# A change to a kernel

A Trainium2 kernel in raw Bass. Each change is traced through the code before it is run; then its result is given, and at the end why.

## The inputs

From the reference program:

~~~python
kernel_name = 'mk_early_fusion_d1_tok_img256_r4_9b449a'
~~~

The reference program's inputs, by name, type and shape:

~~~text
x: float32 [128, 64, 64, 1]
txt: float32 [128, 32, 64]
L0_tok_p_w: float32 [3, 32]
L0_tok_p_b: float32 [32]
L0_tok_fw1: float32 [4, 32, 32, 12, 12, 2]
L0_tok_fw2: float32 [4, 32, 32, 12, 12, 2]
L0_tok_w_w: float32 [4, 32, 32]
L0_tok_w_b: float32 [4, 32]
L0_tok_bn_g: float32 [4, 32]
L0_tok_bn_b: float32 [4, 32]
L0_tok_q_w: float32 [32, 1]
L0_tok_q_b: float32 [1]
L0_attn_E: float32 [64, 256]
L0_attn_Dx: float32 [256, 64]
L0_attn_Dy: float32 [256, 64]
L0_ffn_Wr: float32 [64, 8]
L0_ffn_W1s: float32 [64, 256]
L0_ffn_b1s: float32 [256]
L0_ffn_W2s: float32 [256, 64]
L0_ffn_b2s: float32 [64]
L0_ffn_W1p: float32 [8, 64, 256]
L0_ffn_b1p: float32 [8, 256]
L0_ffn_W2p: float32 [8, 256, 64]
L0_ffn_b2p: float32 [8, 64]
~~~

## The kernel

This version passes the check below. Parts that the changes do not touch are left out, as marked.

~~~python
from contextlib import ExitStack
import numpy as np
import concourse.bass as bass
from concourse import mybir
F32 = mybir.dt.float32
ALU = mybir.AluOpType
ACT = mybir.ActivationFunctionType
AX = mybir.AxisListType
P = 128
S = 64
C = 32
G = P // C
PX = S * S
M1 = M2 = 12
KX = 2 * M1
MODES = M1 * M2
HALF = MODES // 2
CH = 512
NCH = PX // CH
NB = 18
# ... lines 21 to 24 left out
ACC = DCZ + 2
# ... lines 26 to 64 left out
        col = 16 * r + 4 * (x % 4) + 2 * (a % 2) + a // 2
# ... lines 66 to 68 left out
        col = 16 * a + 4 * r + x % 4
# ... lines 70 to 98 left out
def at_least(eng, sem, value):
    if isinstance(value, int) and value <= 0:
        return
    eng.wait_ge(sem, value)
def walk(eng, n, body, head=2):
# ... lines 104 to 118 left out
class Semaphores:
    def __init__(self, ctx, nc):
        def sem(name):
            return ctx.enter_context(nc.semaphore(name))
# ... lines 123 to 125 left out
        self.const_in = sem("const_in")
        self.u_in0 = sem("u_in0")
        self.u_in1 = sem("u_in1")
        self.u_in2 = sem("u_in2")
# ... lines 130 to 134 left out
        self.vt_ready = sem("vt_ready")
        self.fy_done = sem("fy_done")
        self.a_ready = sem("a_ready")
        self.t2_done = sem("t2_done")
        self.a2_ready = sem("a2_ready")
        self.fx_done = sem("fx_done")
        self.sp_ready = sem("sp_ready")
        self.sp_out0 = sem("sp_out0")
        self.sp_out1 = sem("sp_out1")
        self.w_in = sem("w_in")
        self.w_tmp = sem("w_tmp")
# ... lines 146 to 151 left out
        self.ix_done = sem("ix_done")
        self.s_ready = sem("s_ready")
        self.tt_done = sem("tt_done")
        self.t_ready = sem("t_ready")
        self.um_done = sem("um_done")
        self.uo_ready = sem("uo_ready")
        self.st_done = sem("st_done")
        self.u_out0 = sem("u_out0")
        self.u_out1 = sem("u_out1")
        self.u_out2 = sem("u_out2")
# ... lines 162 to 178 left out
        self.gm_done = sem("gm_done")
        self.gm_ready = sem("gm_ready")
# ... lines 181 to 216 left out
    def __init__(self, eng, sem, base=0):
        self.eng, self.sem, self.base, self.n = eng, sem, base, 0
# ... lines 219 to 222 left out
def transform_y(nc, K, ps, vt):
    for t in range(2):
        for a in range(4):
            for g in range(G):
                rows = slice(C * a, C * a + C)
                rhs = vt[rows, g, :].rearrange("p (x t c) -> p t x c", t=2, c=C)[:, t]
                ins = nc.tensor.matmul(ps[C * g:C * g + C, a, :], K["dfty"][rows, t, :], rhs, start=(t == 0), stop=(t == 1))
    return ins
def transform_x(nc, K, ps, at):
    for s in range(2):
        for t in range(2):
            for j in range(2):
                for g in range(G):
                    rows = slice(C * g, C * g + C)
                    ins = nc.tensor.matmul(ps[64 * j:64 * j + 64, g, 0:6 * C], K["dftx"][rows, s, t, :],
                                           at[rows, s, :, 16 * t + 6 * j:16 * t + 6 * j + 6],
                                           start=(s == 0 and t == 0), stop=(s == 1 and t == 1))
    return ins
def turn_pixels(nc, vt, px, half, pair):
    def cols(t):
        return t[:, 2 * pair:2 * pair + 2, CH * half:CH * half + CH]
    return nc.vector.transpose(cols(vt), cols(px.rearrange("p (g m) -> p g m", g=G)))
def turn_rows(nc, at, ps, s):
    return nc.vector.transpose(at[:, s], ps[:, 2 * s:2 * s + 2].rearrange("p a (x c) -> p c a x", c=C))
def turn_modes(nc, sp, ps):
    return nc.vector.transpose(sp[:, :, :, :], ps[:, :, 0:6 * C].rearrange("p g (c k) -> p g k c", k=6))
PIECES = 16
def turn_weights(eng, done, K, piece, earlier=None):
    w, tmp, base = K["mixw"], K["mixtmp"], 3 * (piece if earlier is None else earlier)
    k, t = piece // PIECES, piece % PIECES
    rows = slice(64 * k + C, 64 * k + 2 * C)
# ... lines 254 to 269 left out
def image_phase(nc, sems, K, images, isp, fw, d):
    s = sems
    size, folds = C * MODES // PIECES, 2 * C * MODES // CH
    with ExitStack() as ctx:
        px = ctx.enter_context(nc.sbuf_tensor("im_u", [P, PX], F32))
        vt = ctx.enter_context(nc.sbuf_tensor("im_vt", [P, G, 1024], F32))
        at = ctx.enter_context(nc.sbuf_tensor("im_at", [P, 2, C, 32], F32))
        sp = ctx.enter_context(nc.sbuf_tensor("im_sp", [P, G, 6, 32], F32))
# ... lines 278 to 280 left out
        ps = ctx.enter_context(nc.psum_tensor("im_ps", [P, 2, 4, CH], F32))
# ... lines 282 to 402 left out
        rows = slice(C * g, C * g + C)
# ... lines 404 to 407 left out
        rows = slice(C * g, C * g + C)
# ... lines 409 to 439 left out
def mix_vector(nc, dve, s, K, M, first, raw):
    ve = nc.vector
# ... lines 442 to 463 left out
    for n in range(NB):
# ... lines 465 to 485 left out
        if n == 4:
            dve.wait_ge(s.zt_done, 10)
            for x in range(1, M1):
                at = B * ((x - 1) % 4)
# ... lines 490 to 493 left out
def mix_tensor(nc, pe, s, K, M, first):
# ... lines 495 to 502 left out
        pe.nop(nofuse=True)
    else:
        pe.wait_ge(s.wall_in, 64)
        nc.tensor.matmul(zb[0:C, 1, 1, 0:P], K["gacc"][:, :], K["wall"][:, :], start=True, stop=True).then_inc(s.gw_done, 1)
    zw = K["pwbd"][:, :] if first else K["wbd"][:, 1, :]
    for n in range(NB):
# ... lines 509 to 514 left out
        pe.nop(nofuse=True)
        for j in range(2):
            for r in range(2):
                for k in range(2):
                    rows = slice(64 * k + C * r, 64 * k + C * r + C)
                    at = 64 * j + C * r
# ... lines 521 to 525 left out
        pe.nop(nofuse=True)
        for x4 in range(4):
            x = 4 * xq + x4
            for j in range(2):
                for r in range(2):
                    for k in range(2):
                        rows = slice(64 * k, 64 * k + 64)
                        at = 64 * j + C * r
# ... lines 534 to 536 left out
def norm_vector(nc, dve, s, K, B, first, scale_bias, w, t, st, ones, ps):
    ve = nc.vector
    scale, bias = scale_bias
    inv = 1.0 / (B * PX)
    c = Chain(dve, s.n_step)
    c.then(ve.tensor_tensor(w[:, :], K["acc"][:, :], K["wtab"][:, :], ALU.mult))
    c.then(ve.tensor_reduce(t[:, 0:1], w[:, :], AX.X, ALU.add))
    c.then(ve.bn_stats(st[:, 0:6], K["dc"][:, :]))
    c.then(ve.bn_aggr(st[:, 6:8], st[:, 0:6]))
    if first:
        gram, pst = K["gram"], K["pst"]
        c.then(ve.memset(ones[:, :], 1.0))
        c.then(ve.tensor_tensor(t[:, 1:2], gram[:, 3:4], gram[:, 3:4], ALU.mult))
        c.then(ve.scalar_tensor_tensor(out=gram[:, 0:1], in0=t[:, 1:2], scalar=-1.0 / PX, in1=gram[:, 0:1],
                                       op0=ALU.mult, op1=ALU.add))
    dve.sem_inc(s.aggr, 1)
    dve.wait_ge(s.pe_step, 1)
    width = 6 if first else 3
    c.then(ve.tensor_copy(t[:, 2:2 + width], ps[:, 0:width]))
    if first:
        c.then(ve.tensor_tensor(t[:, 9:10], pst[:, 0:1], t[:, 5:6], ALU.mult))
        for q in range(2):
            c.then(ve.tensor_tensor(t[:, 10:11], pst[:, 1 + q:2 + q], t[:, 6 + q:7 + q], ALU.mult))
            c.then(ve.scalar_tensor_tensor(out=t[:, 9:10], in0=t[:, 10:11], scalar=2.0, in1=t[:, 9:10],
                                           op0=ALU.mult, op1=ALU.add))
        c.then(ve.tensor_tensor(t[:, 9:10], t[:, 9:10], pst[:, 0:1], ALU.mult))
        c.then(ve.tensor_tensor(t[:, 2:3], t[:, 2:3], t[:, 9:10], ALU.add))
        for q in range(2):
            c.then(ve.tensor_tensor(t[:, 10:11], pst[:, 1 + q:2 + q], pst[:, 1 + q:2 + q], ALU.mult))
            c.then(ve.tensor_scalar(t[:, 10:11], t[:, 10:11], float(B), None, ALU.mult))
            c.then(ve.tensor_tensor(t[:, 10:11], t[:, 10:11], K["grid_sq"][:, 0:1], ALU.mult))
            c.then(ve.tensor_tensor(t[:, 2:3], t[:, 2:3], t[:, 10:11], ALU.add))
    c.then(ve.tensor_scalar(t[:, 8:9], t[:, 2:3], inv, EPS, ALU.mult, ALU.add))
    c.then(ve.tensor_scalar(t[:, 9:10], t[:, 4:5], 1.0 / PX / PX, None, ALU.mult))
    c.then(ve.tensor_tensor(t[:, 8:9], t[:, 8:9], t[:, 9:10], ALU.add))
    dve.sem_inc(s.aggr, 1)
    dve.wait_ge(s.act_step, 1)
    c.then(ve.reciprocal(t[:, 12:13], t[:, 11:12]))
    c.then(ve.tensor_tensor(scale, t[:, 12:13], K["bn_g"][:, 0:1], ALU.mult))
    c.then(ve.scalar_tensor_tensor(out=t[:, 13:14], in0=t[:, 3:4], scalar=1.0 / PX, in1=K["w_b"][:, 0:1],
                                   op0=ALU.mult, op1=ALU.add))
    c.then(ve.tensor_tensor(t[:, 13:14], K["w_b"][:, 0:1], t[:, 13:14], ALU.subtract))
    c.then(ve.tensor_tensor(t[:, 13:14], t[:, 13:14], scale, ALU.mult))
    c.then(ve.tensor_tensor(bias, K["bn_b"][:, 0:1], t[:, 13:14], ALU.add))
    dve.sem_inc(s.aggr, 1)
def norm_tensor(nc, pe, s, K, first, t, st, ones, ps):
    pe.wait_ge(s.aggr, 1)
    if first:
        nc.tensor.matmul(ps[:, 3:6], ones[:, :], K["gram"][:, 0:3], start=True, stop=True)
    else:
        pe.wait_ge(s.gw_ready, 1)
        nc.tensor.matmul(ps[:, 0:1], K["gw"][:, :], K["one"][:, :], start=True, stop=False)
    nc.tensor.matmul(ps[:, 0:1], K["groupsum"][:, :], t[:, 0:1], start=first, stop=True)
    nc.tensor.matmul(ps[:, 1:3], K["groupsum"][0:C, :], st[:, 6:8], start=True, stop=True).then_inc(s.pe_step, 1)
def inverse_x(nc, K, ps, yt, s):
    for t in range(2):
        for j in range(2):
            for g in range(G):
                rows = slice(64 * j, 64 * j + 64)
                ins = nc.tensor.matmul(ps[C * g:C * g + C, 2 * s + j, 192 * t:192 * t + 192], K["idftx"][rows, t, C * s:C * s + C],
                                       yt[rows, :, g, :], start=True, stop=True)
    return ins
def turn_inverse(nc, st, ps, s):
    return nc.vector.transpose(st[:, s].rearrange("p h c x -> p c h x"),
                               ps[:, 2 * s:2 * s + 2, :].rearrange("p j (m c) -> p c j m", c=C))
def inverse_y(nc, K, ps, st, half):
    for d in range(2):
        for b in range(4):
            for a1 in range(2):
                for g in range(G):
                    rows, col = slice(C * g, C * g + C), 256 * d + S * b
# ... lines 608 to 611 left out
def gram_product(nc, ps, vt):
    for k in range(P):
        block = vt[:, k // 32, C * (k % 32):C * (k % 32) + C]
        ins = nc.tensor.matmul(ps[C * (k % 4):C * (k % 4) + C, :], block, block, start=(k < 4), stop=(k >= P - 4))
    return ins
# ... lines 617 to 622 left out
def layer_phase(nc, sems, tag, K, V, n, images, isp, par, fw, layer, scale_bias, grid_ft):
    s = sems
    first = images is not None
    scale, bias = scale_bias
    with ExitStack() as ctx:
        v = ctx.enter_context(nc.sbuf_tensor(f"p_v{tag}", [P, 3, PX], F32))
        vt = ctx.enter_context(nc.sbuf_tensor(f"p_vt{tag}", [P, G, 1024], F32))
        at = ctx.enter_context(nc.sbuf_tensor(f"p_at{tag}", [P, 2, C, 32], F32))
        sp = ctx.enter_context(nc.sbuf_tensor(f"p_sp{tag}", [P, G, 6, 32], F32))
        st = ctx.enter_context(nc.sbuf_tensor(f"p_t{tag}", [P, 2, 16, C, 2], F32))
        yt = ctx.enter_context(nc.sbuf_tensor(f"p_yt{tag}", [P, 6, G, C], F32))
        ps = ctx.enter_context(nc.psum_tensor(f"p_ps{tag}", [P, 2, 4, CH], F32))
        n_w = ctx.enter_context(nc.sbuf_tensor(f"n_w{tag}", [P, ACC], F32))
# ... lines 636 to 643 stand in the diff
        if first:
            raw = v[:, 1:3].rearrange("p q m -> p (q m)")[:, 0:4 * PB * HALF].rearrange("p (q j b m) -> p q j b m", q=2, j=2, m=HALF)
# ... lines 646 to 671 stand in the diff
                for q in range(2):
                    for k in range(2):
                        for ri in range(2):
                            at = 64 * k + C * ri + 1
                            for j in range(2):
                                eng.dma_start(raw[at:at + 3, q, j], grid_ft[k, ri, :, j].rearrange("p (o m) -> p o m", o=1)
                                              .broadcast_to([3, PB, HALF])).then_inc(s.const_in, 16)
                for p in range(NP):
# ... lines 680 to 682 left out
                    for k in range(2):
                        for ri in range(2):
                            at = 64 * k + C * ri
# ... lines 686 to 700 stand in the diff
            channel_weights(eng, s, K, par, layer + 1, 1, s.next_in)
            eng.wait_ge(s.mix_done, NB)
# ... lines 703 to 715 stand in the diff
                pool.wait_ge(s.sp_ready, i + 1)
                for j in range(2):
                    for k in range(2):
                        nc.gpsimd.tensor_copy(view[64 * k:64 * k + 64, :, j, :, G * i:G * i + G],
                                              sp[64 * j:64 * j + 64, :, :, 16 * k:16 * k + M1].rearrange("p g k x -> p k x g"))\
# ... lines 721 to 724 left out
                if 3 <= i < 3 + PIECES:
                    for piece in range(2 * (i - 3), 2 * (i - 3) + 2):
                        turn_weights(pool, s.w_fix, K, piece)
# ... lines 728 to 734 stand in the diff
                                         bias=bias, scale=scale).then_inc(s.uo_ready, 1)
            mix_scalar(nc, act, s, K, M, first, raw)
            act.wait_ge(s.aggr, 2)
# ... lines 738 to 774 stand in the diff
                    dve.wait_ge(s.gm_ready, i)
                    ve.tensor_tensor(total, total, moments, ALU.add).then_inc(s.gm_ready, 1)
            mix_vector(nc, dve, s, K, M, first, raw)
            dve.wait_ge(s.ev_a, NB)
            dve.wait_ge(s.ev_v, NB)
            spectrum_turn(0)
# ... lines 781 to 861 stand in the diff
    NV = 9
    scale, bias = scale_bias
    with ExitStack() as ctx:
        def sb(name, shape):
            return ctx.enter_context(nc.sbuf_tensor("l_" + name, shape, F32))
        n_w, n_t, n_s, n_1 = sb("nw", [P, ACC]), sb("nt", [P, 16]), sb("ns", [C, 8]), sb("n1", [P, 1])
        w_sp, qs = sb("wsp", [P, C]), sb("qs", [P, 4])
        own, scratch = sb("v", [P, 4, PX]), sb("j", [P, 4 * CH + P])
        ps = ctx.enter_context(nc.psum_tensor("l_ps", [P, 8, CH], F32))
# ... lines 871 to 889 left out
        def _(eng):
            def load(k):
                eng.dma_start(v[k % NV], V[order[k]]).then_inc(arrived(k)[0], 16)
# ... lines 893 to 918 left out
        def _(act):
# ... lines 920 to 927 left out
            for t in range(4):
                cols = slice(3 * B * (t % 2), 3 * B * (t % 2) + 3 * B)
# ... lines 930 to 932 left out
            for j in range(2):
                for r in range(2):
                    for k in range(2):
                        at = 64 * j + KX * r + M1 * k
# ... lines 937 to 945 left out
            for a in range(4):
                for t in range(2):
                    at = 32 * a + M2 * t
# ... lines 949 to 1041 left out
def operator(nc, ctx, sems, d, h_img):
# ... lines 1043 to 1045 left out
    def sb(name, shape, c=ctx):
        return c.enter_context(nc.sbuf_tensor("k_" + name, shape, F32))
    K = {
        "mixw": sb("mixw", [P, C * MODES, 2]), "mixtmp": sb("mixtmp", [P, C * MODES // PIECES]), "xm": sb("xm", [P, (2 * HALF + 8) * B]), "images": B,
        "wbd": sb("wbd", [P, 2, P]), "pwbd": sb("pwbd", [P, P]), "pst": sb("pst", [P, 4]), "gram": sb("gram", [P, 4]),
        "w_b": sb("w_b", [P, 1]), "bn_g": sb("bn_g", [P, 1]), "bn_b": sb("bn_b", [P, 1]),
        "acc": sb("acc", [P, ACC]), "dc": sb("dc", [C, P]),
        "gacc": sb("gacc", [P, C]), "wall": sb("wall", [P, P]), "gw": sb("gw", [C, P]), "one": sb("one", [C, 1]),
# ... lines 1054 to 1056 left out
        K[name] = sb(name, list(d[name].shape))
    K["grid_px"] = d["grid_px"]
    sb_t = sb("scale_bias", [P, 2])
    scale_bias = (sb_t[:, 0:1], sb_t[:, 1:2])
    V = nc.dram_tensor("field", (n, P, PX), F32).ap()
# ... lines 1062 to 1064 left out
    par = {"w_w": d["w_w"], "w_b": d["w_b"], "bn_g": d["bn_g"], "bn_b": d["bn_b"]}
# ... lines 1066 to 1068 left out
    for name, shape in (("lift_mix", [P, P]), ("lift_px", [P, P]), ("lift_st", [P, 4])):
        K[name] = sb(name, shape)
# ... lines 1071 to 1089 left out
    ve = nc.vector
# ... lines 1091 to 1095 left out
    chain.then(ve.scalar_tensor_tensor(out=w[:, 1], in0=w[:, 1], scalar=0.25, in1=w[:, 1], op0=ALU.mult, op1=ALU.mult))
# ... lines 1097 to 1100 left out
def token_norm_phase(nc, sems, W, h_img, txt, d, le_dram):
    s = sems
    h = W["e"]
    T, B, D = h.shape
    halves = (slice(0, B // 2), slice(B // 2, B))
    with ExitStack() as ctx:
# ... lines 1107 to 1111 left out
        ps = ctx.enter_context(nc.psum_tensor("t_ps", [P, 6, P], F32))
# ... lines 1113 to 1132 left out
                nc.tensor.transpose(ps[:, q, :], raw[:, q].rearrange("p h d -> p (h d)"), W["eye"][:, :])
            for q in range(2):
                nc.tensor.transpose(ps[0:D, 2 + q, :], rawy[:, q, :], W["eye"][:, :])
            for q in range(2):
                ins = nc.tensor.transpose(ps[:, 4 + q, 0:D], rawe[:, q, :], W["eye"][0:D, 0:D])
# ... lines 1138 to 1150 left out
        def _(dve):
# ... lines 1152 to 1158 left out
            for half, done in zip(halves, (s.in_a, s.in_b)):
                dve.wait_ge(done, 32)
# ... lines 1161 to 1169 left out
            for g, half in enumerate(halves):
                w1, w2, w3 = (w[:, j, half] for j in (1, 2, 3))
# ... lines 1172 to 1174 left out
                c.then(ve.tensor_tensor(w2, w1, w1, ALU.mult))
                c.then(ve.tensor_tensor(w2, w2, w3, ALU.mult))
                c.then(ve.tensor_scalar(w2, w2, EPS, None, ALU.add))
                dve.sem_inc(s.aggr, 1)
                c.then(ve.tensor_tensor(h[:, half], h[:, half], spread_over(w1, D), ALU.mult))
            for g, half in enumerate(halves):
                dve.wait_ge(s.act_step, 5 + g)
# ... lines 1182 to 1188 stand in the diff
    with ExitStack() as ctx:
        et = ctx.enter_context(nc.sbuf_tensor("up_et", [P, 2, CT], F32))
        row = ctx.enter_context(nc.sbuf_tensor("up_row", [P, n // 2, CT], F32))
        pt = ctx.enter_context(nc.psum_tensor("up_t", [P, 2, CH], F32))
        pu = ctx.enter_context(nc.psum_tensor("up_u", [P, 2, 2, CH], F32))
        pr = ctx.enter_context(nc.psum_tensor("up_r", [P, 2, CH], F32))
# ... lines 1195 to 1200 left out
        def _(pe):
            def turned(i):
                at_least(pe, s.vt_ready, i - 1)
                pe.nop(nofuse=True)
                for r in range(4):
                    at = 8 * i + 2 * r
# ... lines 1207 to 1209 left out
            def products(i):
                pe.wait_ge(s.vt_ready, i + 1)
# ... lines 1212 to 1219 left out
                ins.then_inc(s.fy_done, 1)
            def sums(i):
                pe.wait_ge(s.u_in0, 2 * i + 2)
                pe.wait_ge(s.u_in1, 2 * i + 2)
                at_least(pe, s.sp_ready, i // 2 - 1)
                pe.nop(nofuse=True)
                for q in range(2):
                    for h in range(2):
                        at = 32 * (2 * (i % 2) + h)
                        ins = nc.tensor.matmul(image_pairs(pr[at:at + 32, i // 2 % 2, 0:CT]), W["ones"][:, :], tokens_of(i, h, q),
                                               start=(q == 0), stop=(q == 1))
                ins.then_inc(s.fx_done, 1)
# ... lines 1232 to 1240 left out
        def _(act):
            for i in range(n):
                act.wait_ge(s.fy_done, i + 1)
                for q in range(2):
                    nc.scalar.activation(tokens_of(i, 0, q), image_pairs(pu[:, 0, q, 0:CT]), ACT.Relu).then_inc(s.u_in0, 1)
        @block.vector
        def _(dve):
            ve = nc.vector
            def turned_out(i):
                dve.wait_ge(s.tr_done, i + 1)
                at_least(dve, s.fy_done, i - 1)
                ve.tensor_copy(et[:, i % 2, :], pt[:, i % 2, 0:CT]).then_inc(s.vt_ready, 1)
            def sums_out(j):
                dve.wait_ge(s.fx_done, 2 * j + 2)
                ve.tensor_copy(row[:, j, :], pr[:, j % 2, 0:CT]).then_inc(s.sp_ready, 1)
            turned_out(0)
            for i in range(n):
                if i + 1 < n:
                    turned_out(i + 1)
                dve.wait_ge(s.fy_done, i + 1)
                for q in range(2):
                    ve.tensor_scalar(tokens_of(i, 1, q), image_pairs(pu[:, 1, q, 0:CT]), 0.0, None, ALU.max).then_inc(s.u_in1, 1)
                if i >= 2 and i % 2 == 0:
                    sums_out(i // 2 - 1)
# ... lines 1265 to 1270 stand in the diff
                for h in range(2):
# ... lines 1272 to 1277 stand in the diff
    with ExitStack() as ctx:
        us = ctx.enter_context(nc.sbuf_tensor("d_us", [B, T], F32))
        sg = ctx.enter_context(nc.sbuf_tensor("d_sg", [B, T], F32))
# ... lines 1281 to 1284 left out
        def _(eng):
            eng.dma_start(us[:, :], usum).then_inc(s.in_a, 16)
# ... lines 1287 to 1317 left out
def attention_phase(nc, sems, W, h_img, txt, coef, le_dram, e2t_dram):
    s = sems
    T, B, D = W["e"].shape
    NB = 8
    n, HT, CT = B // NB, 4 * T, NB * T
    READ, VALUE, ROW = (slice(NB * j, NB * j + NB) for j in range(3))
    NORM = 8
    with ExitStack() as ctx:
        def sb(name, shape):
            return ctx.enter_context(nc.sbuf_tensor("at_" + name, shape, F32))
# ... lines 1328 to 1338 left out
        st = sb("st", [T, 3 * NB, 6])
# ... lines 1340 to 1502 left out
                        ins = nc.tensor.transpose(ps_t[q][0:D, T * b:T * b + T], src[:, 4 * q + b, :], W["eye"][0:T, 0:T])
# ... lines 1504 to 1563 left out
                        ins = nc.tensor.matmul(logits[:, 8 * b:8 * b + 8], e2t[:, par, T * b:T * b + T], W["Wr"][:, :],
                                               start=True, stop=True)
# ... lines 1566 to 1569 left out
def gate_phase(nc, sems, W, d, gates):
    s = sems
    T, B, D = W["e"].shape
    E = 8
    with ExitStack() as ctx:
        def sb(name, shape):
            return ctx.enter_context(nc.sbuf_tensor("g_" + name, shape, F32))
        p, q, first, tmp = (sb(x, [T, B, E]) for x in ("p", "q", "first", "tmp"))
# ... lines 1578 to 1625 left out
        def _(dve):
# ... lines 1627 to 1655 left out
            h2 = W["h2"]
            c.then(ve.tensor_tensor(h2[:, :, :], h2[:, :, :],
                                    b2s[:, :].rearrange("p (o d) -> p o d", o=1).broadcast_to([T, B, D]), ALU.add))
            for t in range(B // 16):
                dve.wait_ge(s.tr_done, t + 1)
                at_least(dve, s.fx_done, t - 1)
                ve.tensor_copy(mt[:, t, :], pt[t % 2][:, 0:T]).then_inc(s.vt_ready, 1)
                dve.wait_ge(s.fx_done, t + 1)
                for hh in range(2):
# ... lines 1665 to 1702 stand in the diff
                eng.dma_start(ov[i], res[:, par]).then_inc(o_out[par], 16)
            def body(i, par, r, last):
                at_least(eng, s.fy_done, TILES * (i - 1))
                for half in range(2):
                    eng.dma_start(et[D * half:D * half + D, par, :], e2t_dram[:, bass.ds(CT * i, CT)])\
                        .then_inc(e_in[par], 16)
                at_least(eng, s.t_ready, 2 * E * (i - 1))
                eng.dma_start(mask[:, par], gates.rearrange("(o e) (n b) t -> n o e (b t)", o=1, b=NB)[i]
                              .broadcast_to([P, E, CT])).then_inc(m_in[par], 16)
                if not (isinstance(i, int) and i < 2):
                    store(i - 2, par)
            walk(eng, n, body)
            store(n - 2, 0)
            store(n - 1, 1)
            eng.wait_ge(s.u_out0, 8 * n)
# ... lines 1718 to 1731 stand in the diff
                    act.wait_ge(s.fy_done, t + 1)
                    if j % 2 == 0 and not (isinstance(i, int) and i == 0 and j < 6):
                        act.wait_ge(s.fx_done, (E + 1) * i + j // 2 - 2)
                    nc.scalar.activation(ht[:, j % 6, :], ps_h[(2 * par + j) % 4][:, 0:CT], ACT.Gelu,
                                         bias=b1[:, j // 2, j % 2:j % 2 + 1]).then_inc(s.a_ready, 1)
            walk(act, n, body)
        @block.vector
        def _(dve):
            ve = nc.vector
# ... lines 1741 to 1753 stand in the diff
                for j in range(2, TILES):
                    dve.wait_ge(s.a_ready, TILES * i + j + 1)
                    h = ht[:, j % 6, :]
                    ve.tensor_tensor(h, h, mask[:, par, j // 2 - 1, :], ALU.mult).then_inc(s.t_ready, 1)
# ... lines 1758 to 1766 left out
        def _(pe):
            def hidden(i, par, r, e):
                t = TILES * i + 2 * e
                if e == 0:
# ... lines 1771 to 1796 stand in the diff
                later = not (isinstance(i, int) and i == 0)
                for e in range(E + 1):
                    hidden(i, par, r, e)
                    if e >= 2:
                        outputs(i, par, e - 2)
# ... lines 1802 to 1815 stand in the diff
    T = S + L
    def sb(name, shape, c=ctx):
        return c.enter_context(nc.sbuf_tensor("w_" + name, shape, F32))
    usum = nc.dram_tensor("update_sums", (B, T), F32).ap()
    coef = nc.dram_tensor("state_coefficients", (2, B, T), F32).ap()
    le_dram = nc.dram_tensor("normed_rows", (T, B, D), F32).ap()
    e2t_dram = nc.dram_tensor("expert_inputs", (D, B * T), F32).ap()
# ... lines 1823 to 1828 stand in the diff
            eng.dma_start(W["Wr"][:, :], d["Wr"]).then_inc(sems.const_in, 16)
            eng.dma_start(W["eye"][:, :], d["eye"]).then_inc(sems.const_in, 16)
            eng.wait_ge(sems.const_in, 32)
    end_phase(nc, sems)
    with ExitStack() as c:
        for name, shape in (("DxT", [P, 2 * P]), ("DyT", [D, 2 * P]), ("ET", [P, 2, D]), ("decay", [T, T]), ("ones", [P, 32])):
            W[name] = sb(name, shape, c)
# ... lines 1836 to 1842 stand in the diff
        attention_phase(nc, sems, W, h_img, d["txt"], coef, le_dram, e2t_dram)
# ... lines 1844 to 1850 stand in the diff
    h_img = nc.dram_tensor("image_rows", (B // G, G, PX), F32).ap()
    with ExitStack() as ctx:
        sems = Semaphores(ctx, nc)
        with ExitStack() as c:
# ... lines 1855 to 1865 left out
    B, L, D = inputs["txt"].shape
# ... lines 1867 to 1876 left out
~~~

## The check

Each version is built for the chip and then run in the instruction-level simulator with its race detector on. The run must end, and the outputs must be finite and agree with the reference within bounds. A version can fail by a data race, a semaphore race, a deadlock, NaN or inf, wrong values, a read of memory that it has not written, or a refusal by the build. The simulator fills memory that was never written with NaN and refuses most reads of bytes that still belong to an earlier tile.

## Change 1, to the kernel above

~~~diff
--- before.py
+++ after.py
@@ -636,8 +636,8 @@
         n_t = ctx.enter_context(nc.sbuf_tensor(f"n_t{tag}", [P, 16], F32))
         n_s = ctx.enter_context(nc.sbuf_tensor(f"n_s{tag}", [C, 8], F32))
         n_1 = ctx.enter_context(nc.sbuf_tensor(f"n_1{tag}", [P, P if first else 1], F32))
-        u_in, u_out = [s.u_in0, s.u_in1, s.u_in2], [s.u_out0, s.u_out1, s.u_out2]
-        loads = 8 if first else 1
+        u_in, u_out = [s.u_in0, s.u_in1], [s.u_out0, s.u_out1, s.u_out2, s.u_in2]
+        loads, before = (8, 4) if first else (1, 0)
         view = spectra(K)
         M = mix_buffers(K, ps, vt[:, :, :].rearrange("p g m -> p (g m)"))
         raw, PB = None, K["images"] // NP
@@ -646,26 +646,24 @@
         block = ctx.enter_context(nc.Block())
         @block.sync
         def _(eng):
-            def load(i):
-                b = i % 3
-                if i >= 3:
-                    eng.wait_ge(u_out[b], 128 * (i // 3))
-                    eng.wait_ge(s.vt_ready, 4 * (i - 2))
+            def load(i, half):
+                at_least(eng, s.um_done, 2 * i - 1 + half if i else 0)
                 if first:
                     img = images.rearrange("(n g) (r a b) y -> n g a r (b y)", g=G, r=4, a=4)[i]
                     for g in range(G):
-                        eng.dma_start(v[C * g:C * g + 1, b].rearrange("o (a r m) -> o a r m", a=4, r=4), img[g:g + 1])\
-                            .then_inc(u_in[b], 16)
-                        eng.dma_start(v[C * g + 1:C * g + 4, b], K["grid_px"]).then_inc(u_in[b], 16)
+                        for r in range(2 * half, 2 * half + 2):
+                            eng.dma_start(v[C * g:C * g + 1, 0].rearrange("o (a r m) -> o a r m", a=4, r=4)[:, :, r],
+                                          img[g:g + 1, :, r]).then_inc(u_in[half], 16)
                 else:
-                    eng.dma_start(v[:, b], V[i]).then_inc(u_in[b], 16)
+                    eng.dma_start(v[:, 0].rearrange("p (a m) -> p a m", a=4)[:, :, CH * half:CH * half + CH],
+                                  V[i].rearrange("p (a m) -> p a m", a=4)[:, :, CH * half:CH * half + CH]).then_inc(u_in[half], 16)
             def store(i, half):
-                b = i % 3
+                b = i % 2
                 eng.wait_ge(s.uo_ready, 4 * i + 2 * half + 2)
                 for a in range(4):
                     rows, cols = slice(C * a, C * a + C), slice(CH * half, CH * half + CH)
                     eng.dma_start(V[i].rearrange("(g c) (a m) -> a c g m", g=G, a=4)[a][:, :, cols],
-                                  v[rows, b].rearrange("p (g m) -> p g m", g=G)[:, :, cols]).then_inc(u_out[b], 16)
+                                  v[rows, 1 + b].rearrange("p (g m) -> p g m", g=G)[:, :, cols]).then_inc(u_out[2 * b + half], 16)
             if first:
                 channel_weights(eng, s, K, par, layer, 0, s.w_in)
                 eng.wait_ge(s.s_ready, 3)
@@ -686,15 +684,18 @@
                             eng.dma_start(raw[at:at + 1, p % 2], isp[k, ri:ri + 1, :, PB * p:PB * p + PB])\
                                 .then_inc((s.in_a, s.in_b)[p % 2], 16)
                 mix_parameters(eng, s, K, par, layer)
-                load(0)
+                for half in range(2):
+                    for g in range(G):
+                        eng.dma_start(v[C * g + 1:C * g + 4, 0].rearrange("p (a m) -> p a m", a=4)[:, :, CH * half:CH * half + CH],
+                                      K["grid_px"].rearrange("p (a m) -> p a m", a=4)[:, :, CH * half:CH * half + CH])\
+                            .then_inc(u_in[half], 16)
+                    load(0, half)
                 eng.wait_ge(s.xm_v, NP)
                 eng.wait_ge(s.xm_a, NP)
-                load(1)
-                load(2)
             else:
                 dense_weights(eng, s, K, par, layer)
-                for i in range(3):
-                    load(i)
+                for half in range(2):
+                    load(0, half)
                 mix_parameters(eng, s, K, par, layer)
                 channel_weights(eng, s, K, par, layer, 0, s.w_in)
             eng.wait_ge(s.zed_done, NB)
@@ -703,13 +704,13 @@
             for i in range(n):
                 if i < 4:
                     load_weights(eng, s.mixw_in, K, fw, layer + 1, i)
-                store(i, 0)
-                if 3 <= i + 2 < n:
-                    load(i + 2)
-                store(i, 1)
+                for half in range(2):
+                    if i + 1 < n:
+                        load(i + 1, half)
+                    store(i, half)
             eng.wait_ge(s.next_in, 64)
-            for b in range(3):
-                eng.wait_ge(u_out[b], 128 * len(range(b, n, 3)))
+            for b in range(4):
+                eng.wait_ge(u_out[b], 64 * len(range(b // 2, n, 2)))
         @block.gpsimd
         def _(pool):
             for i in range(n):
@@ -728,7 +729,10 @@
         @block.scalar
         def _(act):
             def evict(i, e, half):
-                field = v[:, i % 3].rearrange("p (g m) -> p g m", g=G)
+                field = v[:, 1 + i % 2].rearrange("p (g m) -> p g m", g=G)
+                if i >= 2:
+                    act.wait_ge(u_out[2 * (i % 2) + half], 64 * (i // 2))
+                    act.wait_ge(s.vt_ready, 4 * (i - 2) + 2 * half + 2)
                 act.wait_ge(s.um_done, 2 * i + half + 1)
                 for q in range(2):
                     nc.scalar.activation(field[:, 2 * q:2 * q + 2, CH * half:CH * half + CH], ps[:, e, 2 * q:2 * q + 2, :], ACT.Relu,
@@ -738,37 +742,37 @@
             nc.scalar.activation(n_t[:, 11:12], n_t[:, 8:9], ACT.Sqrt).then_inc(s.act_step, 1)
             act.wait_ge(s.aggr, 3)
             for i in range(n):
-                evict(i, i % 2, 0)
-                evict(i, 1 - i % 2, 1)
+                evict(i, 0, 0)
+                evict(i, 1, 1)
         @block.vector
         def _(dve):
             ve = nc.vector
             def spectrum_turn(i):
                 at_least(dve, s.ix_done, 2 * i)
                 turn_spectrum(nc, K, yt, i).then_inc(s.yt_ready, 1)
-            def inverse_turn(i, e):
+            def inverse_turn(i):
                 for half in range(2):
                     dve.wait_ge(s.ix_done, 2 * i + half + 1)
                     if i >= 1:
                         dve.wait_ge(s.um_done, 2 * (i - 1) + half + 1)
-                    turn_inverse(nc, st, ps[:, e], half).then_inc(s.t_ready, 1)
-            def rows_turn(i, e):
+                    turn_inverse(nc, st, ps[:, 1], half).then_inc(s.t_ready, 1)
+            def rows_turn(i):
                 dve.wait_ge(s.fy_done, i + 1)
                 at_least(dve, s.fx_done, i)
                 for q in range(2):
-                    turn_rows(nc, at, ps[:, e], q).then_inc(s.a2_ready, 1)
-            def pixels_turn(i, half):
+                    turn_rows(nc, at, ps[:, 0], q).then_inc(s.a2_ready, 1)
+            def pixels_turn(i, half, pair):
                 at_least(dve, s.fy_done, i)
                 at_least(dve, s.gm_done, i)
-                for pair in range(2):
-                    dve.wait_ge(s.uo_ready, 4 * i + 2 * half + pair + 1)
-                    turn_pixels(nc, vt, v[:, i % 3], half, pair).then_inc(s.vt_ready, 1)
-            def modes_turn(i, e):
+                dve.wait_ge(s.uo_ready, 4 * i + 2 * half + pair + 1)
+                turn_pixels(nc, vt, v[:, 1 + i % 2], half, pair).then_inc(s.vt_ready, 1)
+            def modes_turn(i):
                 dve.wait_ge(s.fx_done, i + 1)
                 at_least(dve, s.sx_done, 4 * i)
-                turn_modes(nc, sp, ps[:, e]).then_inc(s.sp_ready, 1)
-            def gram_sum(i, e):
-                moments, total = ps[:, e, 0, 256:256 + C], K["gacc"][:, :]
+                turn_modes(nc, sp, ps[:, 0]).then_inc(s.sp_ready, 1)
+            def gram_sum(i):
+                moments, total = ps[:, 1, 0, 0:C], K["gacc"][:, :]
+                dve.wait_ge(s.gm_done, i + 1)
                 if i == 0:
                     ve.tensor_copy(total, moments).then_inc(s.gm_ready, 1)
                 else:
@@ -781,81 +785,100 @@
             dve.wait_ge(s.zt_done, 2 * NB)
             dve.wait_ge(s.ms_done, 2 * NB)
             dve.wait_ge(s.par_in, 16 * 12)
-            norm_vector(nc, dve, s, K, G * n, first, scale_bias, n_w, n_t, n_s, n_1, ps[:, 1, 0])
-            inverse_turn(0, 0)
+            norm_vector(nc, dve, s, K, G * n, first, scale_bias, n_w, n_t, n_s, n_1, ps[:, 0, 0])
+            inverse_turn(0)
+            spectrum_turn(1)
             for i in range(n + 1):
-                e = i % 2
                 if i >= 1:
-                    pixels_turn(i - 1, 1)
+                    rows_turn(i - 1)
+                    gram_sum(i - 1)
+                if i < n:
+                    pixels_turn(i, 0, 0)
+                if i >= 1:
+                    modes_turn(i - 1)
                 if i + 1 < n:
-                    spectrum_turn(i + 1)
-                if i >= 1:
-                    rows_turn(i - 1, e)
-                if i + 1 < n:
-                    inverse_turn(i + 1, 1 - e)
+                    inverse_turn(i + 1)
                 if i < n:
-                    pixels_turn(i, 0)
-                if i >= 1:
-                    modes_turn(i - 1, e)
-                    gram_sum(i - 1, e)
+                    pixels_turn(i, 0, 1)
+                    pixels_turn(i, 1, 0)
+                    pixels_turn(i, 1, 1)
+                if i + 2 < n:
+                    spectrum_turn(i + 2)
         @block.tensor
         def _(pe):
             depth, weights = (4, K["pwbd"][:, :]) if first else (C, K["wbd"][:, 0, :])
-            def pixels(i, e, half):
-                b = i % 3
-                pe.wait_ge(s.t_ready, 2 * i + 2)
+            def pixels(i, half):
+                e = half
+                pe.wait_ge(u_in[half], 16 * loads * i + 16 * (loads + before))
                 if half == 0:
-                    pe.wait_ge(u_in[b], 16 * loads * (i // 3 + 1))
+                    at_least(pe, s.sp_ready, i - 1)
                 else:
-                    at_least(pe, s.sp_ready, i - 1)
+                    pe.wait_ge(s.t_ready, 2 * i + 2)
                     at_least(pe, s.gm_ready, i - 1)
                 pe.nop(nofuse=True)
                 for a in range(4):
                     for g in range(G):
                         rows, col = slice(C * g, C * g + depth), 1024 * a + CH * half
-                        nc.tensor.matmul(ps[C * a:C * a + C, e, g, :], weights[rows, C * g:C * g + C], v[rows, b, col:col + CH],
+                        nc.tensor.matmul(ps[C * a:C * a + C, e, g, :], weights[rows, C * g:C * g + C], v[rows, 0, col:col + CH],
                                          start=True, stop=False, skip_group_check=True)
+                if half == 0:
+                    pe.wait_ge(s.t_ready, 2 * i + 1)
+                    pe.nop(nofuse=True)
                 inverse_y(nc, K, ps[:, e], st, half).then_inc(s.um_done, 1)
-            def spectrum(i, e):
+            def spectrum(i):
                 pe.wait_ge(s.yt_ready, i + 1)
+                if not (isinstance(i, int) and i == 0):
+                    at_least(pe, s.gm_ready, i - 1)
+                    pe.wait_ge(s.uo_ready, 4 * i)
                 for half in range(2):
-                    if i >= 1:
-                        pe.wait_ge(s.uo_ready, 4 * (i - 1) + 2 + half + 1)
                     pe.nop(nofuse=True)
-                    inverse_x(nc, K, ps[:, e], yt, half).then_inc(s.ix_done, 1)
-            def y_product(i, e):
+                    inverse_x(nc, K, ps[:, 1], yt, half).then_inc(s.ix_done, 1)
+            def y_product(i, more):
                 pe.wait_ge(s.vt_ready, 4 * i + 4)
-                if i + 1 < n:
-                    pe.wait_ge(s.uo_ready, 4 * (i + 1) + 2)
+                if more:
+                    pe.wait_ge(s.uo_ready, 4 * i + 6)
+                else:
+                    pe.wait_ge(s.sp_ready, i)
                 pe.nop(nofuse=True)
-                transform_y(nc, K, ps[:, e], vt).then_inc(s.fy_done, 1)
-            def moments(i, e):
-                pe.wait_ge(s.a2_ready, 2 * i + 1)
+                transform_y(nc, K, ps[:, 0], vt).then_inc(s.fy_done, 1)
+            def moments(i, more):
+                if more:
+                    pe.wait_ge(s.uo_ready, 4 * i + 7)
+                else:
+                    pe.wait_ge(s.gm_ready, i)
                 pe.nop(nofuse=True)
-                gram_product(nc, ps[:, e, 0, 256:256 + C], vt).then_inc(s.gm_done, 1)
-            def x_product(i, e):
+                gram_product(nc, ps[:, 1, 0, 0:C], vt).then_inc(s.gm_done, 1)
+            def x_product(i):
                 pe.wait_ge(s.a2_ready, 2 * i + 2)
                 pe.nop(nofuse=True)
-                transform_x(nc, K, ps[:, e], at).then_inc(s.fx_done, 1)
+                transform_x(nc, K, ps[:, 0], at).then_inc(s.fx_done, 1)
+            def forward(i, more):
+                y_product(i, more)
+                moments(i, more)
+                x_product(i)
             mix_tensor(nc, pe, s, K, M, first)
             pe.wait_ge(s.ms_done, 2 * NB)
             pe.wait_ge(s.zt_done, 2 * NB)
-            spectrum(0, 0)
-            norm_tensor(nc, pe, s, K, first, n_t, n_s, n_1, ps[:, 1, 0])
+            spectrum(0)
+            norm_tensor(nc, pe, s, K, first, n_t, n_s, n_1, ps[:, 0, 0])
             if not first:
                 pe.wait_ge(s.w_in, 64)
-            for i in range(n + 1):
-                e = i % 2
-                if i < n:
-                    pixels(i, e, 0)
-                    pixels(i, 1 - e, 1)
+            pe.wait_ge(s.t_ready, 1)
+            for i in range(2):
+                pixels(i, 0)
+                pixels(i, 1)
                 if i >= 1:
-                    y_product(i - 1, e)
-                if i + 1 < n:
-                    spectrum(i + 1, 1 - e)
-                if i >= 1:
-                    moments(i - 1, e)
-                    x_product(i - 1, e)
+                    forward(i - 1, True)
+                spectrum(i + 1)
+            with pe.Fori(2, n - 1) as i:
+                pixels(i, 0)
+                pixels(i, 1)
+                forward(i - 1, True)
+                spectrum(i + 1)
+            pixels(n - 1, 0)
+            pixels(n - 1, 1)
+            forward(n - 2, True)
+            forward(n - 1, False)
 def last_phase(nc, sems, K, L, V, n, par, layer, scale_bias, d, h_img, project, spread):
     s = sems
     B = G * n
@@ -1182,7 +1205,22 @@
                 c.then(ve.reciprocal(w[:, 3, half], w[:, 5, half]))
                 c.then(ve.tensor_tensor(le[:, half], h[:, half], spread_over(w[:, 3, half], D), ALU.mult))
                 dve.sem_inc(s.aggr, 1)
-def update_phase(nc, sems, W, usum):
+def expert_weights(nc, eng, X, d, done):
+    D = d["Wr"].shape[0]
+    E = X["w1"].shape[1] - 1
+    for half in range(2):
+        rows = slice(D * half, D * half + D)
+        eng.dma_start(X["w1"][rows, 0, :], d["W1s"]).then_inc(done, 16)
+        eng.dma_start(X["w1"][rows, 1:, :], d["W1p"].rearrange("e d f -> d e f")).then_inc(done, 16)
+        eng.dma_start(X["units"][rows, :], d["eye"][0:D, 0:D]).then_inc(done, 16)
+    eng.dma_start(X["w2"][:, 0], d["W2s"].rearrange("(t p) d -> p t d", p=P)).then_inc(done, 16)
+    for e in range(E):
+        eng.dma_start(X["w2"][:, 1 + e], d["W2p"][e].rearrange("(t p) d -> p t d", p=P)).then_inc(done, 16)
+    with nc.allow_non_contiguous_dma("biases to partitions"):
+        eng.dma_start(X["b1"][:, 0, :], d["b1s"].rearrange("(t p) -> p t", p=P)).then_inc(done, 16)
+        eng.dma_start(X["b1"][:, 1:, :].rearrange("p e t -> p (e t)"), d["b1p"].rearrange("e (t p) -> p (e t)", p=P)).then_inc(done, 16)
+    return 16 * (6 + 1 + E + 2)
+def update_phase(nc, sems, W, X, d, usum):
     s = sems
     T, B, D = W["e"].shape
     n, CT = B // 8, 4 * T
@@ -1265,6 +1303,7 @@
             sums_out(n // 2 - 1)
         @block.sync
         def _(eng):
+            loaded = expert_weights(nc, eng, X, d, s.w_in)
             eng.wait_ge(s.sp_ready, n // 2)
             rows = usum.rearrange("(j c r h) t -> c h j r t", c=2, r=4, h=2)
             for c in range(2):
@@ -1272,6 +1311,7 @@
                     at = 32 * (2 * c + h)
                     eng.dma_start(rows[c, h:h + 1], row[at:at + 1].rearrange("p j (r t) -> p j r t", r=4)).then_inc(s.y_out0, 16)
             eng.wait_ge(s.y_out0, 64)
+            eng.wait_ge(s.w_in, loaded)
 def decay_phase(nc, sems, usum, coef):
     s = sems
     B, T = usum.shape
@@ -1665,38 +1705,27 @@
                     rows = h2[:, 16 * t + 8 * hh:16 * t + 8 * hh + 8, :]
                     ve.tensor_tensor(rows, rows, pb[2 * (t % 2) + hh][:, :].rearrange("p (b d) -> p b d", b=8), ALU.add)\
                         .then_inc(s.st_done, 1)
-def expert_phase(nc, sems, W, d, out, e2t_dram, gates):
+def expert_phase(nc, sems, W, X, out, e2t_dram, gates):
     s = sems
     T, B, D = W["e"].shape
     E, NB = 8, 4
     n, CT = B // NB, NB * T
-    F = 2 * P
     TILES = 2 * (E + 1)
     with ExitStack() as ctx:
         def sb(name, shape, dt=F32):
             return ctx.enter_context(nc.sbuf_tensor("x_" + name, shape, dt))
-        w1 = sb("w1", [P, E + 1, F])
-        w2 = sb("w2", [P, E + 1, 2, D])
-        b1 = sb("b1", [P, E + 1, 2])
+        w1, w2, b1, units = X["w1"], X["w2"], X["b1"], X["units"]
         et = sb("et", [P, 2, CT])
         mask = sb("mask", [P, 2, E, CT])
         ht = sb("ht", [P, 6, CT])
         total = sb("total", [P, CT])
-        units = sb("units", [P, D])
         res = sb("res", [T, 2, NB, D])
         ps_h = [ctx.enter_context(nc.psum_tensor(f"x_ph{b}", [P, CH], F32)) for b in range(4)]
-        ps_e = [ctx.enter_context(nc.psum_tensor(f"x_pe{b}", [P, CH], F32)) for b in range(2)]
-        ps_r = ctx.enter_context(nc.psum_tensor("x_pr", [T, CH], F32))
+        ps_e = ctx.enter_context(nc.psum_tensor("x_pe", [P, 2, 2, CH], F32))
         o_out, e_in, m_in = [s.u_out0, s.u_out1], [s.u_in0, s.u_in1], [s.y_in0, s.y_in1]
         block = ctx.enter_context(nc.Block())
         @block.sync
         def _(eng):
-            for half in range(2):
-                rows = slice(D * half, D * half + D)
-                eng.dma_start(w1[rows, 0, :], d["W1s"]).then_inc(s.w_in, 16)
-                eng.dma_start(w1[rows, 1:, :], d["W1p"].rearrange("e d f -> d e f")).then_inc(s.w_in, 16)
-            for half in range(2):
-                eng.dma_start(units[D * half:D * half + D, :], d["eye"][0:D, 0:D]).then_inc(s.const_in, 16)
             ov = out.rearrange("(n b) t d -> n t b d", b=NB)
             def store(i, par):
                 eng.wait_ge(s.uo_ready, i + 1)
@@ -1718,14 +1747,6 @@
             eng.wait_ge(s.u_out1, 8 * n)
         @block.scalar
         def _(act):
-            act.dma_start(w2[:, 0], d["W2s"].rearrange("(t p) d -> p t d", p=P)).then_inc(s.w_tmp, 16)
-            for e in range(E):
-                act.dma_start(w2[:, 1 + e], d["W2p"][e].rearrange("(t p) d -> p t d", p=P)).then_inc(s.w_tmp, 16)
-            with nc.allow_non_contiguous_dma("biases to partitions"):
-                act.dma_start(b1[:, 0, :], d["b1s"].rearrange("(t p) -> p t", p=P)).then_inc(s.w_tmp, 16)
-                act.dma_start(b1[:, 1:, :].rearrange("p e t -> p (e t)"),
-                              d["b1p"].rearrange("e (t p) -> p (e t)", p=P)).then_inc(s.w_tmp, 16)
-            act.wait_ge(s.w_tmp, 16 * 11)
             def body(i, par, r, last):
                 for j in range(TILES):
                     t = TILES * i + j
@@ -1741,13 +1762,16 @@
             def totals(i, par):
                 dve.wait_ge(s.fx_done, (E + 1) * (i + 1))
                 at_least(dve, s.um_done, i)
-                ve.tensor_copy(total[:, :], ps_e[par][:, 0:CT]).then_inc(s.s_ready, 1)
+                ve.tensor_copy(total[:, :], ps_e[:, par, 0, 0:CT]).then_inc(s.tt_done, 1)
+                dve.wait_ge(s.tt_done, i + 1)
+                ve.tensor_tensor(total[:, :], total[:, :], ps_e[:, par, 1, 0:CT], ALU.add).then_inc(s.s_ready, 1)
             def rows(i, par, r):
                 dve.wait_ge(s.um_done, i + 1)
                 if not (isinstance(i, int) and i < 2):
                     dve.wait_ge(o_out[par], 16 * r)
-                ve.tensor_tensor(res[:, par], W["h2"][:, bass.ds(NB * i, NB), :],
-                                 ps_r[:, 0:NB * D].rearrange("p (b d) -> p b d", b=NB), ALU.add).then_inc(s.uo_ready, 1)
+                ve.tensor_tensor(res[:, par].rearrange("p (c b) d -> p c b d", c=2),
+                                 W["h2"][:, bass.ds(NB * i, NB), :].rearrange("p (c b) d -> p c b d", c=2),
+                                 ps_e[0:T, par, :, CT:].rearrange("p c (b d) -> p c b d", d=D), ALU.add).then_inc(s.uo_ready, 1)
             def body(i, par, r, last):
                 dve.wait_ge(m_in[par], 16 * r + 16)
                 later = not (isinstance(i, int) and i == 0)
@@ -1771,26 +1795,32 @@
                     pe.wait_ge(e_in[par], 32 * r + 32)
                 if not (isinstance(i, int) and i == 0 and e < 2):
                     pe.wait_ge(s.a_ready, t - 2)
-                for half in range(2):
-                    rows = slice(D * half, D * half + D)
-                    nc.tensor.matmul(ps_h[(2 * par + 2 * e + half) % 4][:, 0:CT], w1[rows, e, P * half:P * half + P],
-                                     et[rows, par, :], start=True, stop=True).then_inc(s.fy_done, 1)
+                pe.nop(nofuse=True)
+                for c in range(2):
+                    for half in range(2):
+                        rows, at = slice(D * half, D * half + D), P * half + D * c
+                        ins = nc.tensor.matmul(ps_h[(2 * par + 2 * e + half) % 4][D * c:D * c + D, 0:CT], w1[rows, e, at:at + D],
+                                               et[rows, par, :], start=True, stop=True)
+                        if c == 1:
+                            ins.then_inc(s.fy_done, 1)
             def outputs(i, par, e):
                 if e == 0:
                     pe.wait_ge(s.a_ready, TILES * i + 2)
-                    at_least(pe, s.s_ready, i - 1)
+                    at_least(pe, s.uo_ready, i - 1)
                 else:
                     pe.wait_ge(s.t_ready, 2 * E * i + 2 * e)
+                pe.nop(nofuse=True)
                 for half in range(2):
-                    ins = nc.tensor.matmul(ps_e[par][D * half:D * half + D, 0:CT], w2[:, e, half, :],
-                                           ht[:, (2 * e + half) % 6, :], start=(e == 0), stop=(e == E),
-                                           skip_group_check=True)
+                    for c in range(2):
+                        rows = slice(D * c, D * c + D)
+                        ins = nc.tensor.matmul(ps_e[D * half:D * half + D, par, c, 0:CT], w2[rows, e, half, :],
+                                               ht[rows, (2 * e + half) % 6, :], start=(e == 0), stop=(e == E),
+                                               skip_group_check=True)
                 ins.then_inc(s.fx_done, 1)
-            def turn(i):
+            def turn(i, par):
                 pe.wait_ge(s.s_ready, i + 1)
-                at_least(pe, s.uo_ready, i)
                 for b in range(NB):
-                    ins = nc.tensor.matmul(ps_r[:, D * b:D * b + D], total[:, T * b:T * b + T], units[:, :],
+                    ins = nc.tensor.matmul(ps_e[0:T, par, b // 2, CT + D * (b % 2):CT + D * (b % 2) + D], total[:, T * b:T * b + T], units[:, :],
                                            start=True, stop=True)
                 ins.then_inc(s.um_done, 1)
             def body(i, par, r, last):
@@ -1802,14 +1832,11 @@
                     elif later:
                         outputs(i - 1, 1 - par, E + e - 1)
                     if e == 4 and later:
-                        turn(i - 1)
+                        turn(i - 1, 1 - par)
                 if last:
                     outputs(i, par, E - 1)
                     outputs(i, par, E)
-                    turn(i)
-            pe.wait_ge(s.w_tmp, 16 * 11)
-            pe.wait_ge(s.w_in, 64)
-            pe.wait_ge(s.const_in, 32)
+                    turn(i, par)
             walk(pe, n, body)
 def tokens(nc, ctx, sems, d, h_img, out):
     B, L, D = d["txt"].shape
@@ -1823,6 +1850,8 @@
     gates = nc.dram_tensor("expert_weights", (8, B, T), F32).ap()
     W = {"gate": sb("gate", [T, B, 8]), "Wr": sb("Wr", [D, 8]), "eye": sb("eye", [P, P]), "h2": sb("h2", [T, B, D])}
     W["e"] = W["h2"]
+    E, F = d["W1p"].shape[0], d["W1p"].shape[2]
+    X = {"w1": sb("w1", [P, E + 1, F]), "w2": sb("w2", [P, E + 1, 2, D]), "b1": sb("b1", [P, E + 1, 2]), "units": sb("units", [P, D])}
     with nc.Block() as block:
         @block.sync
         def _(eng):
@@ -1836,7 +1865,7 @@
         token_norm_phase(nc, sems, W, h_img, d["txt"], d, le_dram)
         end_phase(nc, sems)
         W["x"] = sb("x", [P, 2, B * T], c)
-        update_phase(nc, sems, W, usum)
+        update_phase(nc, sems, W, X, d, usum)
         end_phase(nc, sems)
         decay_phase(nc, sems, usum, coef)
         end_phase(nc, sems)
@@ -1844,7 +1873,7 @@
         end_phase(nc, sems)
     gate_phase(nc, sems, W, d, gates)
     end_phase(nc, sems)
-    expert_phase(nc, sems, W, d, out, e2t_dram, gates)
+    expert_phase(nc, sems, W, X, out, e2t_dram, gates)
     end_phase(nc, sems)
 def program(nc, d, out):
     B = d["x"].shape[0]
~~~

### Trace

1. Hunks in order.
 - layer_phase sems: `u_in` has two, `u_out` has four (`s.u_in2` joins it), `loads, before`.
 - sync: `v[:, 0]` becomes the input slot, loaded by halves; stores leave from `v[:, 1 + b]`.
 - scalar: `evict` writes `v[:, 1 + i % 2]`, with new waits.
 - vector: fixed PSUM sides (0 for rows and modes, 1 for inverse and gram), gram at `ps[:, 1, 0, 0:C]`, norm in `ps[:, 0, 0]`, new order.
 - tensor: fixed sides, `Fori(2, n - 1)`.
 - update_phase: `expert_weights` prefetch on `s.w_in`.
 - expert_phase: weights from X, `ps_e` `[P, 2, 2, CH]`, 64-wide splits, `tt_done`, `turn` into the tail of `ps_e`.
 - tokens: X allocated.

2. Input loads. In the first layer each half gets 4 grid DMAs and 4*2 image DMAs, 12*16 = 192. The wait at i=0 is `16 * loads * i + 16 * (loads + before)` = 192, and at i=1 it is 320 = 192+128. Otherwise it is 16, 32, ... Shapes: destination `[:, :, r]` is [1,4,256], as is `img[g:g + 1, :, r]`; r 0..1 are columns 0..511 of each 1024, which half 0 of `pixels` reads. Could load(1,0) overwrite v[:,0] early? It waits `2 * i - 1 + half` = 1, which pixels(0,0) gives on its last matmul; matmuls complete in order. Half 1 waits for 2. Closed.

3. Output slots. `evict(2, .., half)` waits `u_out[half]` >= 64, four DMAs of store(0, half), and `vt_ready` >= 2 or 4. The turns run (0,0),(0,1),(1,0),(1,1), so those counts cover that half. `store` waits 4i+2half+2, both q's. Two stores on one `u_out` semaphore are two images apart and evict orders them, so the counts cannot mix. Final wait: 64 per image of that parity. `raw` is in v[:,1:3]; its readers finish before norm_vector and t_ready, which precede the first um_done and so the first evict.

4. PSUM side 0. pixels(i,0) needs modes_turn(i-2): `sp_ready` >= i-1. It also needs evict(i-1,0): spectrum(i), earlier on PE, waited `uo_ready` >= 4i. y_product(i-1) waits 4(i-1)+6 = 4i+2, which is evict(i,0) finished. x_product waits for a2_ready 2i+2, after both row turns. The last trip, `forward(n - 1, False)`, waits sp_ready n-1. norm's bank 0 is read by DVE before inverse_turn(0), and PE holds for `t_ready` 1. No gap remains on this side.

5. PSUM side 1. spectrum(i+1) waits gm_ready i (gram_sum(i-1)) and uo_ready 4(i+1). pixels(i,1) waits t_ready 2i+2. moments(i-1) writes bank 0 of the side after uo_ready 4(i-1)+7 = 4i+3: evict(i,1) q=0 has read banks 0-1; q=1 reads banks 2-3, so there is no collision. gram_sum waits gm_done i+1.

6. Is the early half safe? pixels(i,0) now waits only t_ready 2i+1 before inverse_y. inverse_turn may overwrite st[:,0] on um_done of half 0 alone, an unchanged wait that is right only if half 0 reads st[:,0] only. The `t_ready` increment for half 0 comes first. That is consistent.

7. inverse_turn reads 512 columns a bank while inverse_x writes 384. Are columns 384..511 of side 1 written before image 0, which formerly used side 0? If not, the turn would be a read of memory that it has not written. The mix and image-phase writers are left out, and side 0 formerly depended on leftovers in the same way. The printed lines show no failure, but this stays the least certain spot.

8. Deadlock. PE: spectrum(0), norm, pixels(0), spectrum(1), pixels(1), forward(0), spectrum(2). DVE: inverse_turn(0), spectrum_turn(1), pixels_turn(0,0,0), inverse_turn(1), the rest of the turns, spectrum_turn(2). spectrum(1) needs yt_ready 2 and uo_ready 4: both come without later DVE work, as evict(0) has no vt wait. DVE trip 1: rows_turn(0) needs y_product(0), vt 4 and uo 6; pixels(1) has t_ready 4. moments(0) needs uo 7. inverse_turn(2) needs spectrum(2): yt 3, gm_ready 1, uo 8, all prior. Middle trip i: evict(i) needs vt 4(i-2)+4, from DVE trip i-2, and store(i-2), issued before load(i). Last: i=n-2 ends the loop with spectrum(n-1), and the tail follows. No cycle.

9. vt and at: pixels_turn(i) waits fy_done and gm_done >= i; y_product and moments both read vt. rows_turn waits fx_done i. yt: spectrum_turn(i) waits ix_done 2i. Closed.

10. expert_weights: 6+1+8+2 = 17 DMAs, 272 returned and awaited before the phase ends; X has its own storage. The removed w_tmp, w_in and const_in waits are covered by this wait and end_phase. X grows by 9216+4608+72+256 bytes per partition; the total cannot be formed.

11. Expert hidden: row tile `half` always goes to bank parity half, and c moves the output partitions. The Trainium skill's PSUM page warns that different row tiles must not share a bank at once; here they never do. fy_done rises once per half, after c=1, and the earlier c=0 finished before it. Bank reuse: a_ready >= t-2 frees tiles t-4 and t-3.

12. outputs: row tile c goes to bank (par, c); each half starts its own quadrants once at e=0. Does turn's `start=True` clear an open group? turn(i-1) runs at e=4 in bank 1-par, after outputs(i-1, E) at e=1 and after totals read it (s_ready). outputs(i) accumulates in bank par. outputs(i, 0) waits uo_ready i-1, so rows(i-2) has read the tail of the same par. The tail must be 128 columns for b=2, D=64, so T=96; the split is written for it.

13. totals: one PSUM input per instruction; the second waits tt_done i+1 on the copy, and um_done guards total. rows reads `[0:T, par, :, CT:]` after um_done. uo_ready i-1 needs turn(i-2), in PE body i-1, so no cycle shows.

14. No fault was met. The riskiest access is pixels(i,0) beginning on side 0 before the inverse turn ends, closed by `at_least(pe, s.sp_ready, i - 1)` with the later `pe.wait_ge(s.t_ready, 2 * i + 1)`. The remaining doubts are the unwritten columns of step 7 and the unseen space total. The forecast is a pass.

Verdict before the run: it passes the check (chance of passing: 76 in 100).

### Result

The version passed the check. It also gave the right result on a Trainium2 chip.

## Why change 1 passed

A near version failed with a semaphore race:

~~~text
SemaphoreRace: Activation (I-2161) waits for semaphore $136 u_out0 >= 64, which can be met by SP (I-706) (incremented it to 16), SP (I-707) (incremented it to 32), SP (I-708) (incremented it to 48), SP (I-709) (incremented it to 64) and also by SP (I-720) (incremented it to 80), SP (I-721) (incremented it to 96), SP (I-722) (incremented it to 112), SP (I-723) (incremented it to 128): on hardware the wait may pass after either.
~~~

From that version to this one:

~~~diff
--- before.py
+++ after.py
@@ -637,5 +637,5 @@
         n_s = ctx.enter_context(nc.sbuf_tensor(f"n_s{tag}", [C, 8], F32))
         n_1 = ctx.enter_context(nc.sbuf_tensor(f"n_1{tag}", [P, P if first else 1], F32))
-        u_in, u_out = [s.u_in0, s.u_in1], [s.u_out0, s.u_out1]
+        u_in, u_out = [s.u_in0, s.u_in1], [s.u_out0, s.u_out1, s.u_out2, s.u_in2]
         loads, before = (8, 4) if first else (1, 0)
         view = spectra(K)
@@ -664,5 +664,5 @@
                     rows, cols = slice(C * a, C * a + C), slice(CH * half, CH * half + CH)
                     eng.dma_start(V[i].rearrange("(g c) (a m) -> a c g m", g=G, a=4)[a][:, :, cols],
-                                  v[rows, 1 + b].rearrange("p (g m) -> p g m", g=G)[:, :, cols]).then_inc(u_out[b], 16)
+                                  v[rows, 1 + b].rearrange("p (g m) -> p g m", g=G)[:, :, cols]).then_inc(u_out[2 * b + half], 16)
             if first:
                 channel_weights(eng, s, K, par, layer, 0, s.w_in)
@@ -710,6 +710,6 @@
                     store(i, half)
             eng.wait_ge(s.next_in, 64)
-            for b in range(2):
-                eng.wait_ge(u_out[b], 128 * len(range(b, n, 2)))
+            for b in range(4):
+                eng.wait_ge(u_out[b], 64 * len(range(b // 2, n, 2)))
         @block.gpsimd
         def _(pool):
@@ -732,5 +732,5 @@
                 field = v[:, 1 + i % 2].rearrange("p (g m) -> p g m", g=G)
                 if i >= 2:
-                    act.wait_ge(u_out[i % 2], 128 * (i // 2 - 1) + 64 * half + 64)
+                    act.wait_ge(u_out[2 * (i % 2) + half], 64 * (i // 2))
                     act.wait_ge(s.vt_ready, 4 * (i - 2) + 2 * half + 2)
                 act.wait_ge(s.um_done, 2 * i + half + 1)
~~~

The place it could most easily have broken is reuse of an output slot. `evict` for image 2 overwrites one half of `v[:, 1 + i % 2]` while stores of image 0 may still be reading it.

In the near version both halves' stores raised one `u_out[b]`, and half 0's wait was `128 * (i // 2 - 1) + 64 * half + 64`, which is 64 at i = 2. The message shows that value met by SP I-706 to I-709 or by I-720 to I-723. Four increments of 16 up to 64 and four more up to 128 are `store(0, 0)` and `store(0, 1)`, whose completions nothing orders. The Trainium skill's DMA page states the rule: when two DMAs in flight share a semaphore, the later one's early engine increments can fill the count before the earlier one has landed.

Here `.then_inc(u_out[2 * b + half], 16)` gives each parity and half its own semaphore. Four DMAs give 64, and the wait is `64 * (i // 2)`, so 64 at i = 2 needs all four. The next store on that semaphore, `store(i + 2, half)`, waits on `uo_ready` from an `evict` that first passed the wait, so the increments cannot mix. The final wait follows suit with `64 * len(range(b // 2, n, 2))`.

The trace in hindsight. Step 3 decided it: "Two stores on one `u_out` semaphore are two images apart and evict orders them, so the counts cannot mix" is exactly the property that the near version lacked, and its 64 recounts as four DMAs of 16. Step 14 named a PSUM access as riskiest; the near run points to the store semaphores instead. Steps 6 and 7 rested partly on left-out lines (the body of `inverse_y`, the mix and image-phase writers). Step 10 left the space total open, and step 12 inferred T = 96. The result settles for the build and the simulator that the space fits, that the shapes agree and that columns 384 to 511 raised no failure; the chip run gave the right result.

To carry over. When a change splits a buffer's stores into parts that are awaited separately, check that each increment a wait does not count is ordered after that wait or after the increments it counts. One way is to give each separately awaited part its own DMA semaphore and to issue the next store on it only after the earlier wait has passed.
